# First version of a hand-synchronised DeepFM forward kernel: embedding gathers, split-float32r MLP and FM terms, pipelined over four batch tiles

A Trainium2 kernel in raw Bass, reviewed for correctness before it was run.

## The reference

~~~python
import numpy as np
import jax
import jax.numpy as jnp
def _softmax(x, axis=-1):
    return jax.nn.softmax(x, axis=axis)
def _gelu(x):
    return jax.nn.gelu(x, approximate=True)
def _silu(x):
    return jax.nn.silu(x)
def _sigmoid(x):
    return jax.nn.sigmoid(x)
def _layernorm(x, axis=-1, eps=1e-05):
    m = jnp.mean(x, axis=axis, keepdims=True)
    v = jnp.var(x, axis=axis, keepdims=True)
    return (x - m) / jnp.sqrt(v + eps)
def _scatter_add(tgt, idx, src, axis=0):
    return tgt.at[idx].add(src)
def _segment_sum(src, seg, n):
    return jax.ops.segment_sum(src, seg, n)
kernel_name = 'mk_rec_standalone_d1_rec_r8_82b683'
def setup_inputs(seed: int=0):
    np.random.seed(seed)
    _w = jnp.asarray
    def _rec_inputs():
        import jax
        import jax.numpy as jnp
        _rk = jax.random.key(seed)
        r_x_num = -0.00338568 + 1.0005 * jax.random.normal(jax.random.fold_in(_rk, 1), (512, 13), jnp.float32)
        r_x_cat = jnp.stack([jax.random.randint(jax.random.fold_in(jax.random.fold_in(_rk, 2), 0), (512,), 2, 12500, jnp.int32), jax.random.randint(jax.random.fold_in(jax.random.fold_in(_rk, 2), 1), (512,), 1, 99999, jnp.int32), jax.random.randint(jax.random.fold_in(jax.random.fold_in(_rk, 2), 2), (512,), 0, 12500, jnp.int32), jax.random.randint(jax.random.fold_in(jax.random.fold_in(_rk, 2), 3), (512,), 5, 12500, jnp.int32), jax.random.randint(jax.random.fold_in(jax.random.fold_in(_rk, 2), 4), (512,), 20, 99993, jnp.int32), jax.random.randint(jax.random.fold_in(jax.random.fold_in(_rk, 2), 5), (512,), 0, 99993, jnp.int32), jax.random.randint(jax.random.fold_in(jax.random.fold_in(_rk, 2), 6), (512,), 2, 99999, jnp.int32), jax.random.randint(jax.random.fold_in(jax.random.fold_in(_rk, 2), 7), (512,), 2, 99995, jnp.int32), jax.random.randint(jax.random.fold_in(jax.random.fold_in(_rk, 2), 8), (512,), 0, 99999, jnp.int32), jax.random.randint(jax.random.fold_in(jax.random.fold_in(_rk, 2), 9), (512,), 2, 99986, jnp.int32), jax.random.randint(jax.random.fold_in(jax.random.fold_in(_rk, 2), 10), (512,), 4, 99999, jnp.int32), jax.random.randint(jax.random.fold_in(jax.random.fold_in(_rk, 2), 11), (512,), 15, 99999, jnp.int32), jax.random.randint(jax.random.fold_in(jax.random.fold_in(_rk, 2), 12), (512,), 0, 99989, jnp.int32), jax.random.randint(jax.random.fold_in(jax.random.fold_in(_rk, 2), 13), (512,), 5, 99990, jnp.int32), jax.random.randint(jax.random.fold_in(jax.random.fold_in(_rk, 2), 14), (512,), 2, 99996, jnp.int32), jax.random.randint(jax.random.fold_in(jax.random.fold_in(_rk, 2), 15), (512,), 3, 99994, jnp.int32), jax.random.randint(jax.random.fold_in(jax.random.fold_in(_rk, 2), 16), (512,), 0, 99998, jnp.int32), jax.random.randint(jax.random.fold_in(jax.random.fold_in(_rk, 2), 17), (512,), 13, 99998, jnp.int32), jax.random.randint(jax.random.fold_in(jax.random.fold_in(_rk, 2), 18), (512,), 10, 12498, jnp.int32), jax.random.randint(jax.random.fold_in(jax.random.fold_in(_rk, 2), 19), (512,), 0, 99999, jnp.int32), jax.random.randint(jax.random.fold_in(jax.random.fold_in(_rk, 2), 20), (512,), 0, 99995, jnp.int32), jax.random.randint(jax.random.fold_in(jax.random.fold_in(_rk, 2), 21), (512,), 1, 99998, jnp.int32), jax.random.randint(jax.random.fold_in(jax.random.fold_in(_rk, 2), 22), (512,), 1, 99997, jnp.int32), jax.random.randint(jax.random.fold_in(jax.random.fold_in(_rk, 2), 23), (512,), 2, 99989, jnp.int32), jax.random.randint(jax.random.fold_in(jax.random.fold_in(_rk, 2), 24), (512,), 6, 12500, jnp.int32), jax.random.randint(jax.random.fold_in(jax.random.fold_in(_rk, 2), 25), (512,), 2, 99995, jnp.int32)], axis=1)
        return (r_x_num, r_x_cat)
    r_x_num, r_x_cat = _rec_inputs()
    def _L0_rec_setup():
        import jax, jax.numpy as jnp
        import numpy as np
        B = 2048
        N_NUM = 13
        N_FIELDS = 26
        VOCAB = 12500
        K = 64
        HIDDEN = [1024, 512, 256]
        DEEP_IN = N_NUM + N_FIELDS * K
        key = jax.random.key(seed)
        ks = jax.random.split(key, 16)
        x_num = jax.random.normal(ks[0], (B, N_NUM), dtype=jnp.float32)
        x_cat = jax.random.randint(ks[1], (B, N_FIELDS), 0, VOCAB, dtype=jnp.int32)
        bias = jnp.zeros((1,), dtype=jnp.float32)
        w_num = jax.random.normal(ks[2], (N_NUM, 1), dtype=jnp.float32) * 0.1
        lin_cat = jax.random.normal(ks[3], (N_FIELDS, VOCAB, 1), dtype=jnp.float32) * 0.01
        v_num = jax.random.normal(ks[4], (N_NUM, K), dtype=jnp.float32) * 0.01
        v_cat = jax.random.normal(ks[5], (N_FIELDS, VOCAB, K), dtype=jnp.float32) * 0.01
        W1 = jax.random.normal(ks[6], (DEEP_IN, HIDDEN[0]), dtype=jnp.float32) * (1.0 / np.sqrt(DEEP_IN))
        b1 = jnp.zeros((HIDDEN[0],), dtype=jnp.float32)
        W2 = jax.random.normal(ks[7], (HIDDEN[0], HIDDEN[1]), dtype=jnp.float32) * (1.0 / np.sqrt(HIDDEN[0]))
        b2 = jnp.zeros((HIDDEN[1],), dtype=jnp.float32)
        W3 = jax.random.normal(ks[8], (HIDDEN[1], HIDDEN[2]), dtype=jnp.float32) * (1.0 / np.sqrt(HIDDEN[1]))
        b3 = jnp.zeros((HIDDEN[2],), dtype=jnp.float32)
        Wo = jax.random.normal(ks[9], (HIDDEN[2], 1), dtype=jnp.float32) * (1.0 / np.sqrt(HIDDEN[2]))
        bo = jnp.zeros((1,), dtype=jnp.float32)
        return {'x_num': x_num, 'x_cat': x_cat, 'bias': bias, 'w_num': w_num, 'lin_cat': lin_cat, 'v_num': v_num, 'v_cat': v_cat, 'W1': W1, 'b1': b1, 'W2': W2, 'b2': b2, 'W3': W3, 'b3': b3, 'Wo': Wo, 'bo': bo}
    _L0_rec_all = _L0_rec_setup()
    _L0_rec_in = {k: v for k, v in _L0_rec_all.items() if k in ('bias', 'w_num', 'lin_cat', 'v_num', 'v_cat', 'W1', 'b1', 'W2', 'b2', 'W3', 'b3', 'Wo', 'bo')}
    del _L0_rec_all
    return {'r_x_num': r_x_num, 'r_x_cat': r_x_cat, 'L0_rec_bias': _L0_rec_in['bias'], 'L0_rec_w_num': _L0_rec_in['w_num'], 'L0_rec_lin_cat': _L0_rec_in['lin_cat'], 'L0_rec_v_num': _L0_rec_in['v_num'], 'L0_rec_v_cat': _L0_rec_in['v_cat'], 'L0_rec_W1': _L0_rec_in['W1'], 'L0_rec_b1': _L0_rec_in['b1'], 'L0_rec_W2': _L0_rec_in['W2'], 'L0_rec_b2': _L0_rec_in['b2'], 'L0_rec_W3': _L0_rec_in['W3'], 'L0_rec_b3': _L0_rec_in['b3'], 'L0_rec_Wo': _L0_rec_in['Wo'], 'L0_rec_bo': _L0_rec_in['bo']}
def reference(r_x_num, r_x_cat, L0_rec_bias, L0_rec_w_num, L0_rec_lin_cat, L0_rec_v_num, L0_rec_v_cat, L0_rec_W1, L0_rec_b1, L0_rec_W2, L0_rec_b2, L0_rec_W3, L0_rec_b3, L0_rec_Wo, L0_rec_bo):
    import jax
    import jax.numpy as jnp
    def _L0_rec_ref(x_num, x_cat, bias, w_num, lin_cat, v_num, v_cat, W1, b1, W2, b2, W3, b3, Wo, bo):
        import jax, jax.numpy as jnp
        import numpy as np
        B = 2048
        N_NUM = 13
        N_FIELDS = 26
        VOCAB = 12500
        K = 64
        HIDDEN = [1024, 512, 256]
        DEEP_IN = N_NUM + N_FIELDS * K
        fid = jnp.arange(N_FIELDS)[None, :]
        lin = bias + x_num @ w_num + lin_cat[fid, x_cat].sum(axis=1)
        vn = x_num[:, :, None] * v_num[None, :, :]
        vc = v_cat[fid, x_cat]
        v = jnp.concatenate([vn, vc], axis=1)
        sum_v = v.sum(axis=1)
        interactions = 0.5 * (sum_v * sum_v - (v * v).sum(axis=1)).sum(axis=1, keepdims=True)
        deep_in = jnp.concatenate([x_num, vc.reshape(vc.shape[0], -1)], axis=1)
        h = jax.nn.relu(deep_in @ W1 + b1)
        h = jax.nn.relu(h @ W2 + b2)
        h = jax.nn.relu(h @ W3 + b3)
        deep_out = h @ Wo + bo
        return lin + interactions + deep_out
    y = _L0_rec_ref(r_x_num, r_x_cat, L0_rec_bias, L0_rec_w_num, L0_rec_lin_cat, L0_rec_v_num, L0_rec_v_cat, L0_rec_W1, L0_rec_b1, L0_rec_W2, L0_rec_b2, L0_rec_W3, L0_rec_b3, L0_rec_Wo, L0_rec_bo)
    return y
_drawn_inputs = setup_inputs
def setup_inputs(seed=0):
    import zlib
    import numpy as np
    out = dict(_drawn_inputs(seed))
    spreads = {'L0_rec_b1': (0.0, 0.1), 'L0_rec_b2': (0.0, 0.1), 'L0_rec_b3': (0.0, 0.1)}
    factors = {}
    for name, (base, spread) in spreads.items():
        noise = np.random.default_rng([zlib.crc32(name.encode()), seed]).standard_normal(out[name].shape)
        drawn = base * np.exp(spread * noise) if base else spread * noise
        out[name] = jnp.asarray(drawn.astype(out[name].dtype))
    for name, factor in factors.items():
        out[name] = (out[name] * factor).astype(out[name].dtype)
    return out
~~~

## The kernel

A first version; none has passed the check yet.

The kernel computes the whole DeepFM score for 512 rows in four tiles of 128. It gathers 26 embedding rows per sample, forms the linear and pairwise terms on VectorE and ScalarE, and runs the three-layer MLP on TensorE. In the MLP each float32 operand is split into a float32r high part and low part, and three products per chunk recover near-float32 accuracy. Weights are loaded and split once during tile 0. The layer 2, layer 3 and output work of tile t-1 is then interleaved with the gathers and layer 1 of tile t, with hand-placed semaphores.

~~~python
from contextlib import ExitStack
import concourse.bass as bass
from concourse import mybir
P = 128
F32 = mybir.dt.float32
F32R = mybir.dt.float32r
I32 = mybir.dt.int32
ALU = mybir.AluOpType
ACT = mybir.ActivationFunctionType
AX = mybir.AxisListType
NUM = 13
FIELDS, VOCAB, K = 26, 12500, 64
ROW = K + 1
BATCH = 512
TILES = BATCH // P
H1, H2, H3 = 1024, 512, 256
CHUNKS = FIELDS * K // P
GROUPS = (CHUNKS + 1) // 2
HALF = 512
STACK = 32
NV = K + 2
W1_ITEMS, W2_ITEMS, W3_ITEMS = CHUNKS, (H1 // P) * H2 // H1, (H2 // P) * H3 // H1
W_ITEMS = W1_ITEMS + W2_ITEMS + W3_ITEMS
ITEMS = 2 + W_ITEMS
RING = 4
def fields_of(j):
    return 4 * j, min(4 * j + 4, FIELDS)
def chunks_of(j):
    return 2 * j, min(2 * j + 2, CHUNKS)
def x_slot(j):
    return 2 if j == GROUPS - 1 else j % 2
def items_in_group(j):
    cuts = [0, 4, 7, 10, 13, 16, W_ITEMS, W_ITEMS]
    return range(2 + cuts[j], 2 + cuts[j + 1])
def deepfm_kernel(nc, x_cat, table, x_rows, num_weights, num_vectors, biases, row_consts, weights, out):
    with ExitStack() as ctx:
        def sb(name, shape, dt=F32):
            return ctx.enter_context(nc.sbuf_tensor(name, shape, dt))
        def ps(name, shape):
            return ctx.enter_context(nc.psum_tensor(name, shape, F32))
        def sem(name):
            return ctx.enter_context(nc.semaphore(name))
        cat = sb("cat", [P, TILES, FIELDS], I32)
        wrap = sb("wrap", [P, TILES * FIELDS])
        field_base = sb("field_base", [P, TILES, FIELDS], I32)
        row_all = sb("row_all", [P, TILES + 1, FIELDS], I32)
        row_now = sb("row_now", [P, FIELDS], I32)
        g = sb("g", [P, CHUNKS, 2 * ROW])
        ident = sb("ident", [P, P])
        ones = sb("ones", [P, P], F32R)
        raw = sb("raw", [P, RING, H1])
        w_hi = sb("w_hi", [P, W_ITEMS, H1], F32R)
        w_lo = sb("w_lo", [P, W_ITEMS, H1], F32R)
        num_w = sb("num_w", [P, H1], F32R)
        vec_raw = sb("vec_raw", [P, NV])
        num_v = sb("num_v", [P, NV], F32R)
        bias_w = sb("bias_w", [P, HALF], F32R)
        consts = sb("consts", [P, H3 + 2])
        x_num_all = sb("x_num_all", [P, BATCH], F32R)
        x_num_now = sb("x_num_now", [P, P], F32R)
        x_sq = sb("x_sq", [STACK, BATCH])
        v_sq = sb("v_sq", [STACK, 1])
        x_hi = sb("x_hi", [P, 5, P], F32R)
        x_lo = sb("x_lo", [P, 5, P], F32R)
        h1t_hi = sb("h1t_hi", [P, H1 // P, P], F32R)
        h1t_lo = sb("h1t_lo", [P, H1 // P, P], F32R)
        h2t_hi = sb("h2t_hi", [P, H2 // P, P], F32R)
        h2t_lo = sb("h2t_lo", [P, H2 // P, P], F32R)
        junk_sq = sb("junk_sq", [P, 4 * K])
        junk_h3 = sb("junk_h3", [P, H3])
        junk_fm = sb("junk_fm", [P, K])
        field_sum = sb("field_sum", [P, GROUPS, ROW])
        sq_sum = sb("sq_sum", [P, GROUPS])
        num_terms = sb("num_terms", [P, TILES, NV + 2])
        lin_const = sb("lin_const", [P, 1])
        num_sq_half = sb("num_sq_half", [P, TILES])
        s_vec = sb("s_vec", [P, ROW])
        s_all = sb("s_all", [P, ROW])
        fm_a = sb("fm_a", [P, 1])
        fm_b = sb("fm_b", [P, 1])
        fm_c = sb("fm_c", [P, 1])
        fm = sb("fm", [P, 1])
        deep = sb("deep", [P, 1])
        result = sb("result", [P, 1])
        h1 = raw[:, 0, :]
        h2 = raw[:, 1, 0:H2]
        acc1 = [ps(f"acc1_{i}", [P, HALF]) for i in range(2)]
        xt_ps = [ps(f"xt_ps{i}", [P, HALF]) for i in range(2)]
        ht_ps = [ps(f"ht_ps{i}", [P, HALF]) for i in range(2)]
        acc2 = ps("acc2", [P, HALF])
        acc3 = ps("acc3", [P, HALF])
        cat_in = sem("cat_in")
        small_in = sem("small_in")
        raw_in = [sem(f"raw_in{s}") for s in range(RING)]
        rows_in = [sem(f"rows_in{j}") for j in range(GROUPS)]
        base_made = sem("base_made")
        consts_made = sem("consts_made")
        ident_made = sem("ident_made")
        index_step = sem("index_step")
        rows_ready = sem("rows_ready")
        hi_made = sem("hi_made")
        lo_made = sem("lo_made")
        squares_made = sem("squares_made")
        vec_made = sem("vec_made")
        num_ps = sem("num_ps")
        num_step = sem("num_step")
        x_num_ready = sem("x_num_ready")
        num_added = sem("num_added")
        xt_done = sem("xt_done")
        xhi_done = sem("xhi_done")
        xlo_done = sem("xlo_done")
        l1_done = sem("l1_done")
        l1_half0 = sem("l1_half0")
        squared = sem("squared")
        summed = sem("summed")
        relu1a = sem("relu1a")
        relu1b = sem("relu1b")
        h1t_done = sem("h1t_done")
        h1hi_done = sem("h1hi_done")
        h1lo_done = sem("h1lo_done")
        l2_done = sem("l2_done")
        relu2 = sem("relu2")
        h2t_done = sem("h2t_done")
        h2hi_done = sem("h2hi_done")
        h2lo_done = sem("h2lo_done")
        l3_done = sem("l3_done")
        fm_step = sem("fm_step")
        fm_done = sem("fm_done")
        deep_done = sem("deep_done")
        result_done = sem("result_done")
        stored = sem("stored")
        block = ctx.enter_context(nc.Block())
        def x_cols(j):
            c0, c1 = chunks_of(j)
            s = 2 * x_slot(j)
            return slice(s, s + c1 - c0)
        def embeddings(j):
            c0, c1 = chunks_of(j)
            return g[:, c0:c1, 1:1 + 2 * K]
        def linear(j):
            c0, c1 = chunks_of(j)
            return g[:, c0:c1, 0:2 * ROW:2 * ROW - 1]
        @block.sync
        def _(sp):
            sp.dma_start(cat[:, :, :], x_cat.rearrange("(t p) f -> p t f", p=P)).then_inc(cat_in, 16)
            for i in range(ITEMS):
                if i >= RING:
                    sp.wait_ge(hi_made, i - RING + 1)
                    sp.wait_ge(lo_made, i - RING + 1)
                slot = raw[:, i % RING, :]
                if i == 0:
                    sp.dma_start(slot, num_weights).then_inc(raw_in[0], 16)
                elif i == 1:
                    sp.dma_start(slot[:, 0:BATCH], x_rows).then_inc(raw_in[1], 16)
                    sp.dma_start(slot[:, BATCH:BATCH + HALF], biases).then_inc(raw_in[1], 16)
                else:
                    sp.dma_start(slot, weights[i - 2]).then_inc(raw_in[i % RING], 16)
            with sp.Fori(0, TILES) as t:
                sp.wait_ge(result_done, t + 1)
                sp.dma_start(out[bass.ds(t * P, P), :], result[:, :]).then_inc(stored, 16)
            sp.wait_ge(stored, 16 * TILES)
        @block.gpsimd
        def _(pool):
            pool.iota(field_base[:, :, :], [[0, TILES], [VOCAB, FIELDS]], base=0,
                      channel_multiplier=0).then_inc(base_made, 1)
            pool.memset(row_all[:, TILES, :], 0).then_inc(base_made, 1)
            pool.memset(ident[:, :], 0.0).then_inc(consts_made, 1)
            pool.wait_ge(consts_made, 1)
            pool.affine_select(out=ident[:, :], in_=ident[:, :], compare_op=ALU.not_equal, fill=1.0,
                               base=0, pattern=[[-1, P]], channel_multiplier=1).then_inc(ident_made, 1)
            def gathers(t, first):
                for j in range(GROUPS):
                    pool.wait_ge(rows_ready, t * GROUPS + j + 1)
                    if not first:
                        pool.wait_ge(xt_done, (t - 1) * GROUPS + j + 1)
                        pool.wait_ge(squared, (t - 1) * GROUPS + j + 1)
                        pool.wait_ge(summed, 2 * ((t - 1) * GROUPS + j + 1))
                    for f in range(*fields_of(j)):
                        pool.indirect_dma_start(
                            g[:, f // 2, (f % 2) * ROW:(f % 2 + 1) * ROW], None, table,
                            bass.IndirectOffsetOnAxis(row_now[:, f:f + 1], 0)).then_inc(rows_in[j], 16)
            gathers(0, True)
            with pool.Fori(1, TILES) as t:
                gathers(t, False)
        def rows_landed(eng, t, j):
            f0, f1 = fields_of(j)
            eng.wait_ge(rows_in[j], (t + 1) * 16 * (f1 - f0))
        def item_landed(eng, i):
            eng.wait_ge(raw_in[i % RING], 16 * (i // RING + 1 + (i % RING == 1)))
        @block.scalar
        def _(act):
            act.dma_start(vec_raw[:, :], num_vectors).then_inc(small_in, 16)
            act.dma_start(consts[:, :], row_consts).then_inc(small_in, 16)
            def high_part(i):
                item_landed(act, i)
                act.activation(w_hi[:, i - 2, :], raw[:, i % RING, :], ACT.Copy).then_inc(hi_made, 1)
            def num_now(t):
                act.activation(x_num_now[:, :], x_num_all[:, bass.ds(t * P, P)].bitcast(F32),
                               ACT.Copy).then_inc(x_num_ready, 1)
            item_landed(act, 0)
            act.activation(num_w[:, :], raw[:, 0, :], ACT.Copy).then_inc(hi_made, 1)
            item_landed(act, 1)
            act.activation(x_sq[:, :], raw[0:STACK, 1, 0:BATCH], ACT.Square).then_inc(squares_made, 1)
            act.wait_ge(small_in, 32)
            act.activation(junk_sq[0:STACK, 0:K], vec_raw[0:STACK, 0:K], ACT.Square,
                           accum_out=v_sq[:, :]).then_inc(squares_made, 1)
            act.activation(num_v[:, :], vec_raw[:, :], ACT.Copy).then_inc(squares_made, 1)
            act.activation(bias_w[:, :], raw[:, 1, BATCH:BATCH + HALF], ACT.Copy)\
               .then_inc(squares_made, 1)
            act.activation(x_num_all[:, :], raw[:, 1, 0:BATCH], ACT.Copy).then_inc(hi_made, 1)
            act.wait_ge(lo_made, 2)
            num_now(0)
            def group(t, j, first):
                n = t * GROUPS + j
                c0, c1 = chunks_of(j)
                width = (c1 - c0) * P
                if 2 <= j < GROUPS - 1:
                    act.wait_ge(l1_done, n - 1)
                elif not first:
                    act.wait_ge(l1_done, {0: n - 2, 1: n - 2, GROUPS - 1: n - GROUPS + 1}[j])
                act.wait_ge(xt_done, n + 1)
                act.activation(x_hi[:, x_cols(j), :], xt_ps[j % 2][:, 0:width], ACT.Copy)\
                   .then_inc(xhi_done, 1)
                f0, f1 = fields_of(j)
                rows_landed(act, t, j)
                if j == 0 and not first:
                    act.wait_ge(fm_done, t)
                act.activation(junk_sq[:, 0:(f1 - f0) * K], embeddings(j), ACT.Square,
                               accum_out=sq_sum[:, j:j + 1]).then_inc(squared, 1)
            def hidden1_high(t):
                for a in range(2):
                    act.wait_ge(h1t_done, 2 * t + a + 1)
                    act.activation(h1t_hi[:, 4 * a:4 * a + 4, :], ht_ps[a][:, :], ACT.Copy)\
                       .then_inc(h1hi_done, 1)
            def hidden2_relu(t):
                act.wait_ge(l2_done, t + 1)
                act.activation(h2, acc2[:, :], ACT.Relu).then_inc(relu2, 1)
            def hidden2_high(t):
                act.wait_ge(h2t_done, t + 1)
                act.activation(h2t_hi[:, :, :], ht_ps[0][:, :], ACT.Copy).then_inc(h2hi_done, 1)
            def finish_layer1(t, first):
                if first:
                    act.wait_ge(lo_made, ITEMS)
                act.wait_ge(l1_half0, t + 1)
                act.activation(h1[:, 0:HALF], acc1[0][:, :], ACT.Relu).then_inc(relu1a, 1)
            for j in range(GROUPS):
                for i in items_in_group(j):
                    high_part(i)
                group(0, j, True)
            finish_layer1(0, True)
            with act.Fori(1, TILES) as t:
                act.wait_ge(num_added, t)
                num_now(t)
                for j in range(GROUPS):
                    group(t, j, False)
                    if j == 0:
                        hidden1_high(t - 1)
                    if j == 2:
                        hidden2_relu(t - 1)
                    if j == 3:
                        hidden2_high(t - 1)
                finish_layer1(t, False)
            hidden1_high(TILES - 1)
            hidden2_relu(TILES - 1)
            hidden2_high(TILES - 1)
        @block.vector
        def _(dve):
            flat = cat[:, :, :].rearrange("p t f -> p (t f)")
            rows = row_all[:, 0:TILES, :].rearrange("p t f -> p (t f)")
            base = field_base[:, :, :].rearrange("p t f -> p (t f)")
            dve.wait_ge(cat_in, 16)
            dve.tensor_scalar(wrap[:, :], flat, 0.0, float(VOCAB), ALU.is_lt, ALU.mult)\
               .then_inc(index_step, 1)
            dve.wait_ge(index_step, 1)
            dve.tensor_tensor(wrap[:, :], wrap[:, :], flat, ALU.add).then_inc(index_step, 1)
            dve.wait_ge(index_step, 2)
            dve.tensor_scalar(wrap[:, :], wrap[:, :], 0.0, float(VOCAB - 1), ALU.max, ALU.min)\
               .then_inc(index_step, 1)
            dve.wait_ge(index_step, 3)
            dve.wait_ge(base_made, 2)
            dve.tensor_tensor(row_now[:, :], wrap[:, 0:FIELDS], base[:, 0:FIELDS], ALU.add)\
               .then_inc(rows_ready, GROUPS)
            dve.tensor_tensor(rows, wrap[:, :], base, ALU.add).then_inc(index_step, 1)
            dve.memset(ones[:, :].bitcast(F32), 1.0).then_inc(consts_made, 1)
            def low_rows(tile, source, lo, hi):
                part = tile[lo:hi, :]
                return dve.tensor_tensor(part, source[lo:hi, :], part.bitcast(F32), ALU.subtract)
            dve.wait_ge(hi_made, 1)
            low_rows(num_w, raw[:, 0, :], STACK, 2 * STACK)
            low_rows(num_w, raw[:, 0, :], 3 * STACK, P).then_inc(lo_made, 1)
            dve.wait_ge(squares_made, 4)
            low_rows(num_v, vec_raw, STACK, 2 * STACK)
            low_rows(num_v, vec_raw, 3 * STACK, P).then_inc(vec_made, 1)
            low_rows(bias_w, raw[:, 1, BATCH:BATCH + HALF], STACK, 2 * STACK)
            low_rows(bias_w, raw[:, 1, BATCH:BATCH + HALF], 3 * STACK, P).then_inc(vec_made, 1)
            dve.wait_ge(hi_made, 2)
            low_rows(x_num_all, raw[:, 1, 0:BATCH], 2 * STACK, P).then_inc(lo_made, 1)
            def low_part(i):
                dve.wait_ge(hi_made, i + 1)
                dve.tensor_tensor(w_lo[:, i - 2, :], raw[:, i % RING, :],
                                  w_hi[:, i - 2, :].bitcast(F32), ALU.subtract).then_inc(lo_made, 1)
            def numeric_terms():
                dve.wait_ge(num_ps, 1)
                dve.tensor_copy(num_terms[:, :, :],
                                acc3[:, 0:TILES * (NV + 2)].rearrange("p (t v) -> p t v", t=TILES))\
                   .then_inc(num_step, 1)
                dve.wait_ge(small_in, 32)
                dve.tensor_tensor(lin_const[:, :], consts[:, H3:H3 + 1], consts[:, H3 + 1:H3 + 2],
                                  ALU.add).then_inc(num_step, 1)
                dve.wait_ge(num_step, 2)
                dve.tensor_scalar(num_sq_half[:, :], num_terms[:, :, NV], -0.5, lin_const[:, :],
                                  ALU.mult, ALU.add).then_inc(num_step, 1)
                dve.wait_ge(num_step, 3)
                dve.tensor_tensor(num_terms[:, :, K], num_terms[:, :, K], num_sq_half[:, :],
                                  ALU.add).then_inc(num_step, 1)
            def group(t, j):
                n = t * GROUPS + j
                c0, c1 = chunks_of(j)
                width = (c1 - c0) * P
                f0, f1 = fields_of(j)
                dve.wait_ge(xhi_done, n + 1)
                dve.tensor_tensor(x_lo[:, x_cols(j), :],
                                  xt_ps[j % 2][:, 0:width].rearrange("p (c b) -> p c b", b=P),
                                  x_hi[:, x_cols(j), :].bitcast(F32), ALU.subtract).then_inc(xlo_done, 1)
                rows_landed(dve, t, j)
                dve.tensor_reduce(field_sum[:, j, 0:K],
                                  embeddings(j).rearrange("p c (a k) -> p k c a", a=2),
                                  AX.XY, ALU.add).then_inc(summed, 1)
                dve.tensor_reduce(field_sum[:, j, K:ROW], linear(j), AX.XY, ALU.add)\
                   .then_inc(summed, 1)
                dve.tensor_copy(row_now[:, f0:f1], row_all[:, t + 1, f0:f1]).then_inc(rows_ready, 1)
            def hidden1_low(t):
                for a in range(2):
                    dve.wait_ge(h1hi_done, 2 * t + a + 1)
                    dve.tensor_tensor(h1t_lo[:, 4 * a:4 * a + 4, :],
                                      ht_ps[a][:, :].rearrange("p (c b) -> p c b", b=P),
                                      h1t_hi[:, 4 * a:4 * a + 4, :].bitcast(F32), ALU.subtract)\
                       .then_inc(h1lo_done, 1)
            def hidden2_low(t):
                dve.wait_ge(h2hi_done, t + 1)
                dve.tensor_tensor(h2t_lo[:, :, :], ht_ps[0][:, :].rearrange("p (c b) -> p c b", b=P),
                                  h2t_hi[:, :, :].bitcast(F32), ALU.subtract).then_inc(h2lo_done, 1)
            def finish_tile(t, first):
                dve.wait_ge(l3_done, t + 1)
                dve.scalar_tensor_tensor(junk_h3[:, :], acc3[:, 0:H3], 0.0, consts[:, 0:H3],
                                         ALU.max, ALU.mult, accum_out=deep[:, :]).then_inc(deep_done, 1)
                dve.wait_ge(deep_done, t + 1)
                dve.wait_ge(fm_done, t + 1)
                if not first:
                    dve.wait_ge(stored, 16 * t)
                dve.tensor_tensor(result[:, :], deep[:, :], fm[:, :], ALU.add).then_inc(result_done, 1)
            def finish_layer1(t, first):
                dve.wait_ge(l1_done, (t + 1) * GROUPS)
                dve.tensor_scalar(h1[:, HALF:H1], acc1[1][:, :], 0.0, None, ALU.max).then_inc(relu1b, 1)
                dve.wait_ge(summed, 2 * (t + 1) * GROUPS)
                dve.tensor_reduce(s_vec[:, :], field_sum[:, :, :].rearrange("p j k -> p k j"), AX.X,
                                  ALU.add).then_inc(fm_step, 1)
                dve.wait_ge(fm_step, 5 * t + 1)
                dve.tensor_tensor(s_all[:, :], s_vec[:, :], num_terms[:, t, 0:ROW], ALU.add)\
                   .then_inc(fm_step, 1)
                dve.wait_ge(squared, (t + 1) * GROUPS)
                dve.tensor_reduce(fm_b[:, :], sq_sum[:, :], AX.X, ALU.add).then_inc(fm_step, 1)
                dve.wait_ge(fm_step, 5 * t + 3)
                dve.tensor_tensor_reduce(junk_fm[:, :], s_all[:, 0:K], s_all[:, 0:K], 0.5, 0.0,
                                         ALU.mult, ALU.add, fm_a[:, :]).then_inc(fm_step, 1)
                dve.scalar_tensor_tensor(fm_c[:, :], fm_b[:, :], -0.5, s_all[:, K:ROW],
                                         ALU.mult, ALU.add).then_inc(fm_step, 1)
                dve.wait_ge(fm_step, 5 * t + 5)
                dve.tensor_tensor(fm[:, :], fm_c[:, :], fm_a[:, :], ALU.add).then_inc(fm_done, 1)
            for j in range(GROUPS):
                for i in items_in_group(j):
                    low_part(i)
                if j == 1:
                    numeric_terms()
                group(0, j)
            dve.wait_ge(num_step, 4)
            finish_layer1(0, True)
            with dve.Fori(1, TILES) as t:
                for j in range(GROUPS):
                    group(t, j)
                    if j == 0:
                        hidden1_low(t - 1)
                    if j == 3:
                        hidden2_low(t - 1)
                    if j == 4:
                        finish_tile(t - 1, True)
                finish_layer1(t, False)
            hidden1_low(TILES - 1)
            hidden2_low(TILES - 1)
            finish_tile(TILES - 1, False)
        @block.tensor
        def _(pe):
            def numeric_terms():
                pe.wait_ge(lo_made, 2)
                pe.wait_ge(vec_made, 2)
                for t in range(TILES):
                    at = t * (NV + 2)
                    pe.matmul(acc3[:, at:at + NV], x_num_all[:, t * P:(t + 1) * P], num_v[:, :],
                              start=True, stop=True)
                    mm = pe.matmul(acc3[:, at + NV:at + NV + 1], x_sq[:, t * P:(t + 1) * P], v_sq[:, :],
                                   start=True, stop=True)
                mm.then_inc(num_ps, 1)
            def turn_rows(t, j, first):
                n = t * GROUPS + j
                if j >= 2:
                    pe.wait_ge(xlo_done, n - 1)
                elif not first:
                    pe.wait_ge(xlo_done, {0: n, 1: n - 2}[j])
                rows_landed(pe, t, j)
                for a, c in enumerate(range(*chunks_of(j))):
                    mm = pe.transpose(xt_ps[j % 2][:, a * P:(a + 1) * P], g[:, c, 1:1 + P],
                                      ident[:, :])
                mm.then_inc(xt_done, 1)
            def start_layer1(t, first):
                pe.wait_ge(x_num_ready, t + 1)
                if not first:
                    pe.wait_ge(relu1a, t)
                    pe.wait_ge(relu1b, t)
                for a in range(2):
                    mm = pe.matmul(acc1[a][:, :], x_num_now[:, :], num_w[:, a * HALF:(a + 1) * HALF],
                                   start=True, stop=False)
                mm.then_inc(num_added, 1)
            def layer1(t, j, first):
                n = t * GROUPS + j
                c0, c1 = chunks_of(j)
                if first:
                    pe.wait_ge(hi_made, 2 + c1)
                    pe.wait_ge(lo_made, 2 + c1)
                pe.wait_ge(xhi_done, n + 1)
                pe.wait_ge(xlo_done, n + 1)
                for c in range(c0, c1):
                    s = 2 * x_slot(j) + c - c0
                    for a in range(2):
                        w = slice(a * HALF, (a + 1) * HALF)
                        pe.matmul(acc1[a][:, :], x_hi[:, s, :], w_hi[:, c, w], start=False, stop=False)
                        pe.matmul(acc1[a][:, :], x_hi[:, s, :], w_lo[:, c, w], start=False, stop=False)
                        mm = pe.matmul(acc1[a][:, :], x_lo[:, s, :], w_hi[:, c, w], start=False,
                                       stop=(c == CHUNKS - 1))
                        if c == CHUNKS - 1 and a == 0:
                            mm.then_inc(l1_half0, 1)
                mm.then_inc(l1_done, 1)
            def turn_hidden1(t, first):
                for a, relu in enumerate((relu1a, relu1b)):
                    pe.wait_ge(relu, t + 1)
                    if a == 0:
                        if not first:
                            pe.wait_ge(h2lo_done, t)
                    elif not first:
                        pe.wait_ge(h1lo_done, 2 * t)
                    for c in range(4):
                        mm = pe.transpose(ht_ps[a][:, c * P:(c + 1) * P],
                                          h1[:, a * HALF + c * P:a * HALF + (c + 1) * P], ident[:, :])
                    mm.then_inc(h1t_done, 1)
            def layer2(t, half, first):
                if half == 0:
                    if not first:
                        pe.wait_ge(relu2, t)
                    pe.matmul(acc2[:, :], ones[0:2 * STACK, :], bias_w[0:2 * STACK, :],
                              start=True, stop=False)
                pe.wait_ge(h1hi_done, 2 * t + half + 1)
                pe.wait_ge(h1lo_done, 2 * t + half + 1)
                for c in range(4 * half, 4 * half + 4):
                    item, at = W1_ITEMS + c // 2, (c % 2) * H2
                    hi, lo = w_hi[:, item, at:at + H2], w_lo[:, item, at:at + H2]
                    pe.matmul(acc2[:, :], h1t_hi[:, c, :], hi, start=False, stop=False)
                    pe.matmul(acc2[:, :], h1t_hi[:, c, :], lo, start=False, stop=False)
                    mm = pe.matmul(acc2[:, :], h1t_lo[:, c, :], hi, start=False, stop=(c == 7))
                if half == 1:
                    mm.then_inc(l2_done, 1)
            def turn_hidden2(t):
                pe.wait_ge(relu2, t + 1)
                pe.wait_ge(h1lo_done, 2 * t + 1)
                for c in range(4):
                    mm = pe.transpose(ht_ps[0][:, c * P:(c + 1) * P], h2[:, c * P:(c + 1) * P],
                                      ident[:, :])
                mm.then_inc(h2t_done, 1)
            def layer3(t, first):
                if first:
                    pe.wait_ge(num_step, 1)
                else:
                    pe.wait_ge(deep_done, t)
                pe.matmul(acc3[:, 0:H3], ones[2 * STACK:P, :], bias_w[2 * STACK:P, 0:H3],
                          start=True, stop=False)
                pe.wait_ge(h2hi_done, t + 1)
                pe.wait_ge(h2lo_done, t + 1)
                for c in range(4):
                    hi = w_hi[:, W1_ITEMS + W2_ITEMS, c * H3:(c + 1) * H3]
                    lo = w_lo[:, W1_ITEMS + W2_ITEMS, c * H3:(c + 1) * H3]
                    pe.matmul(acc3[:, 0:H3], h2t_hi[:, c, :], hi, start=False, stop=False)
                    pe.matmul(acc3[:, 0:H3], h2t_hi[:, c, :], lo, start=False, stop=False)
                    mm = pe.matmul(acc3[:, 0:H3], h2t_lo[:, c, :], hi, start=False, stop=(c == 3))
                mm.then_inc(l3_done, 1)
            pe.wait_ge(ident_made, 1)
            pe.wait_ge(consts_made, 2)
            numeric_terms()
            for j in range(GROUPS):
                turn_rows(0, j, True)
                if j == 0:
                    start_layer1(0, True)
                layer1(0, j, True)
            pe.wait_ge(hi_made, ITEMS)
            pe.wait_ge(lo_made, ITEMS)
            with pe.Fori(1, TILES) as t:
                for j in range(GROUPS):
                    turn_rows(t, j, False)
                    if j == 0:
                        start_layer1(t, False)
                        turn_hidden1(t - 1, False)
                    if j == 1:
                        layer2(t - 1, 0, False)
                    if j == 2:
                        layer2(t - 1, 1, False)
                    if j == 3:
                        turn_hidden2(t - 1)
                    if j == 4:
                        layer3(t - 1, False)
                    layer1(t, j, False)
            turn_hidden1(TILES - 1, False)
            layer2(TILES - 1, 0, False)
            layer2(TILES - 1, 1, False)
            turn_hidden2(TILES - 1)
            layer3(TILES - 1, False)
def kernel(r_x_num, r_x_cat, L0_rec_bias, L0_rec_w_num, L0_rec_lin_cat, L0_rec_v_num, L0_rec_v_cat,
           L0_rec_W1, L0_rec_b1, L0_rec_W2, L0_rec_b2, L0_rec_W3, L0_rec_b3, L0_rec_Wo, L0_rec_bo):
    import numpy as np
    import concourse.bacc as bacc
    from concourse.bass_utils import run_bass_kernel_spmd
    f32 = np.float32
    x_num, x_cat = np.asarray(r_x_num), np.ascontiguousarray(r_x_cat)
    W1, W2, W3 = np.asarray(L0_rec_W1), np.asarray(L0_rec_W2), np.asarray(L0_rec_W3)
    v_cat, lin_cat = np.asarray(L0_rec_v_cat), np.asarray(L0_rec_lin_cat)
    table = np.empty((FIELDS, VOCAB, ROW), f32)
    table[0::2, :, 1:], table[0::2, :, :1] = v_cat[0::2], lin_cat[0::2]
    table[1::2, :, :K], table[1::2, :, K:] = v_cat[1::2], lin_cat[1::2]
    table = table.reshape(FIELDS * VOCAB, ROW)
    x_rows = np.zeros((4, STACK, BATCH), f32)
    x_rows[:, :NUM] = x_num.T
    x_rows[:, NUM] = 1.0
    num_weights = np.zeros((4, STACK, H1), f32)
    num_weights[:, :NUM] = W1[:NUM]
    num_weights[:, NUM] = np.asarray(L0_rec_b1)
    num_vectors = np.zeros((4, STACK, NV), f32)
    num_vectors[:, :NUM, :K] = np.asarray(L0_rec_v_num)
    num_vectors[:, :NUM, K:K + 1] = np.asarray(L0_rec_w_num)
    biases = np.zeros((4, STACK, HALF), f32)
    biases[0:2, 0, :H2] = np.asarray(L0_rec_b2)
    biases[2:4, 0, :H3] = np.asarray(L0_rec_b3)
    row_consts = np.empty((P, H3 + 2), f32)
    row_consts[:, :H3] = np.asarray(L0_rec_Wo)[:, 0]
    row_consts[:, H3] = np.asarray(L0_rec_bias)
    row_consts[:, H3 + 1] = np.asarray(L0_rec_bo)
    weights = np.concatenate([
        W1[NUM:].reshape(W1_ITEMS, P, H1),
        W2.reshape(W2_ITEMS, 2, P, H2).transpose(0, 2, 1, 3).reshape(W2_ITEMS, P, H1),
        W3.reshape(W3_ITEMS, 4, P, H3).transpose(0, 2, 1, 3).reshape(W3_ITEMS, P, H1)])
    arrays = {"x_cat": x_cat, "table": table, "x_rows": x_rows.reshape(P, BATCH),
              "num_weights": num_weights.reshape(P, H1), "num_vectors": num_vectors.reshape(P, NV),
              "biases": biases.reshape(P, HALF), "row_consts": row_consts, "weights": weights}
    nc = bacc.Bacc("TRN2", target_bir_lowering=False, num_devices=1)
    args = [nc.dram_tensor(f"in_{name}", a.shape, mybir.dt.from_np(a.dtype), kind="ExternalInput").ap()
            for name, a in arrays.items()]
    out = nc.dram_tensor("out", (BATCH, 1), F32, kind="ExternalOutput").ap()
    deepfm_kernel(nc, *args, out)
    r = run_bass_kernel_spmd(nc, [{f"in_{name}": a for name, a in arrays.items()}], core_ids=[0])
    return r.results[0]["out"]
~~~

## The check

The check is the build for the chip, then a run in the instruction-level simulator with its race detector on. The run must end, and the outputs must be finite and agree with the reference within bounds. The ways it can end:

A. it passes
B. a data race: two accesses to the same memory (SBUF, PSUM or DRAM) that nothing orders, a PSUM bank conflict among them
C. a semaphore race: a wait that different increments can meet, or an increment or clear that is not ordered with a wait and can change what the wait sees
D. deadlock or hang: instructions wait on each other for ever, whether the build finds the cycle, the simulator stops, or the run times out
E. NaN or inf turns up in an output or on the way
F. wrong values: finite, but they differ from the reference by more than the check allows
G. a read of memory that was never written or still holds another tile's data, or an access out of bounds
H. the build refuses the kernel: no space, an operand or instruction that the hardware rules do not allow, or a check of the builder such as low-precision accumulation
I. the chip stops the program with an error

## The review, before the run

**Output path (least trust).** `result` is one [128,1] buffer for all four tiles.
- DVE writes it in `finish_tile`. SP reads it with `sp.dma_start(out[bass.ds(t * P, P), :], result[:, :]).then_inc(stored, 16)`.
- The guard for reuse is `if not first: dve.wait_ge(stored, 16 * t)`.
- The loop calls `finish_tile(t - 1, True)` for trips 1, 2 and 3, so tiles 0, 1 and 2 all skip that guard. Only `finish_tile(TILES - 1, False)` waits, for 48.
- Tile 1's write therefore needs only `l3_done`, `deep_done` and `fm_done`, none of which descends from SP's store of `result`. Tile 2's write against tile 1's store is the same.
- SP does not wait on `stored` until after its loop. The Trainium skill, "DMA: Bandwidth & Descriptors", makes the full completion count the proof that a transfer is finished.
- The values probably survive, because a tile of work lies between the two, but nothing orders the accesses. Every sibling call (`layer3(t - 1, False)`, `turn_hidden1(t - 1, False)`) passes False and accepts a trivial wait at tile 0.

**`consts_made`.** Pool's `memset(ident)` and DVE's `memset(ones)` both increment it, and Pool does `wait_ge(consts_made, 1)`. DVE's increment follows `base_made` 2, which Pool raises before the ident memset, so either increment could meet that wait. In time Pool wins, because DVE also waits for the index load. A strict semaphore check could object early in the run. PE's wait for 2 is sound.

**acc3 padding.** Each tile occupies NV+2 = 68 columns. The matmuls write 0..65 and 66. `tensor_copy(num_terms[:, :, :], acc3[:, 0:TILES * (NV + 2)]...)` also reads columns 67, 135, 203 and 271, which were never written. No later read takes them, so the result stays finite. A check on every read or intermediate value would stop here.

**Checked and found safe.**
- Weight ring: item i waits for hi/lo count i-3, which covers item i-4. Slot 1's double load is counted by `(i % RING == 1)`: 32, then 48.
- `h1` and `h2` alias raw slots 0 and 1. ACT waits `lo_made` 20; DVE waits `l1_done` 7, which PE raises after waiting for `xlo_done` 7, and that DVE increment comes after DVE's read of item 16.
- Gathers: `rows_ready` starts at 7 and gains one per group, against waits of 7t+j+1. `g` is reused only after `xt_done`, `squared` and `summed`. `row_now` is rewritten after `rows_landed`. The extra `row_all` slot is zeroed.
- `row_all` has no direct wait on `index_step` 4. The later `consts_made` increment reaches DVE again through PE and ACT, given in-order DVE completion.
- `xt_ps`: bank 0 is reused at j=0 after `xlo_done` n and bank 1 at j=1 after n-2. Both cover the last user.
- `x_hi` slots: `l1_done` n-1, n-2 and n-6 match the previous users. `x_lo` follows through `xhi_done`.
- `acc1` restarts after `relu1a` and `relu1b`; `acc2` after `relu2`; `acc3` after `deep_done`. The numeric copy precedes layer 3 by DVE order and `xlo_done`.
- `ht_ps[0]` alternates between hidden 1 and hidden 2 under `h2lo_done` and `h1lo_done`.
- FM steps: five increments per tile, with waits 5t+1, 5t+3 and 5t+5. `sq_sum` reuse waits `fm_done`.
- Deadlock: following j=0..6 on PE, ACT and DVE, each wait is fed by an earlier step.
- Layout: even and odd field rows put `lin` at columns 0 and 129. The W2 and W3 repacking matches `c // 2` and `c * H3`.
- Numerics: clamping to VOCAB-1 matches the reference's indexing, and the high/low stacks cover all four products of the numeric features.
- Space: about 209,000 bytes per partition against the about 208 KiB in the Trainium skill, "SBUF — State Buffer". PSUM uses all eight banks.

**Build doubts.** These are the float32 `memset` through a bitcast into a float32r matmul operand, `then_inc(rows_ready, GROUPS)` of 7 on a compute instruction, and activations whose input and output differ in rank. None is plainly illegal.

Chances: A 4%, B 47%, C 17%, D 2%, E 8%, F 2%, G 8%, H 11%, I 1%.

Forecast: B

## The result

The version failed with a semaphore race.

~~~text
SemaphoreRace: DVE (I-580) increments semaphore 114:consts_made from 1 to 2 and is not ordered after Pool (I-130)'s wait for it >= 1, which can be met by Pool (I-126) (incremented it to 1) and also by this update: on hardware the wait may pass after either.
~~~

## The repair

A later version passed the same check. Against the failing version:

~~~diff
--- before.py
+++ after.py
@@ -94,7 +94,8 @@
         raw_in = [sem(f"raw_in{s}") for s in range(RING)]
         rows_in = [sem(f"rows_in{j}") for j in range(GROUPS)]
         base_made = sem("base_made")
-        consts_made = sem("consts_made")
+        zeros_made = sem("zeros_made")
+        ones_made = sem("ones_made")
         ident_made = sem("ident_made")
         index_step = sem("index_step")
         rows_ready = sem("rows_ready")
@@ -164,14 +165,14 @@
             pool.iota(field_base[:, :, :], [[0, TILES], [VOCAB, FIELDS]], base=0,
                       channel_multiplier=0).then_inc(base_made, 1)
             pool.memset(row_all[:, TILES, :], 0).then_inc(base_made, 1)
-            pool.memset(ident[:, :], 0.0).then_inc(consts_made, 1)
-            pool.wait_ge(consts_made, 1)
+            pool.memset(ident[:, :], 0.0).then_inc(zeros_made, 1)
+            pool.wait_ge(zeros_made, 1)
             pool.affine_select(out=ident[:, :], in_=ident[:, :], compare_op=ALU.not_equal, fill=1.0,
                                base=0, pattern=[[-1, P]], channel_multiplier=1).then_inc(ident_made, 1)
-            def gathers(t, first):
+            for t in range(TILES):
                 for j in range(GROUPS):
                     pool.wait_ge(rows_ready, t * GROUPS + j + 1)
-                    if not first:
+                    if t > 0:
                         pool.wait_ge(xt_done, (t - 1) * GROUPS + j + 1)
                         pool.wait_ge(squared, (t - 1) * GROUPS + j + 1)
                         pool.wait_ge(summed, 2 * ((t - 1) * GROUPS + j + 1))
@@ -179,9 +180,6 @@
                         pool.indirect_dma_start(
                             g[:, f // 2, (f % 2) * ROW:(f % 2 + 1) * ROW], None, table,
                             bass.IndirectOffsetOnAxis(row_now[:, f:f + 1], 0)).then_inc(rows_in[j], 16)
-            gathers(0, True)
-            with pool.Fori(1, TILES) as t:
-                gathers(t, False)
         def rows_landed(eng, t, j):
             f0, f1 = fields_of(j)
             eng.wait_ge(rows_in[j], (t + 1) * 16 * (f1 - f0))
@@ -225,6 +223,10 @@
                 rows_landed(act, t, j)
                 if j == 0 and not first:
                     act.wait_ge(fm_done, t)
+                if j == 0 and first:
+                    act.wait_ge(squares_made, 2)
+                else:
+                    act.wait_ge(squared, n)
                 act.activation(junk_sq[:, 0:(f1 - f0) * K], embeddings(j), ACT.Square,
                                accum_out=sq_sum[:, j:j + 1]).then_inc(squared, 1)
             def hidden1_high(t):
@@ -281,7 +283,7 @@
             dve.tensor_tensor(row_now[:, :], wrap[:, 0:FIELDS], base[:, 0:FIELDS], ALU.add)\
                .then_inc(rows_ready, GROUPS)
             dve.tensor_tensor(rows, wrap[:, :], base, ALU.add).then_inc(index_step, 1)
-            dve.memset(ones[:, :].bitcast(F32), 1.0).then_inc(consts_made, 1)
+            dve.memset(ones[:, :].bitcast(F32), 1.0).then_inc(ones_made, 1)
             def low_rows(tile, source, lo, hi):
                 part = tile[lo:hi, :]
                 return dve.tensor_tensor(part, source[lo:hi, :], part.bitcast(F32), ALU.subtract)
@@ -301,8 +303,8 @@
                                   w_hi[:, i - 2, :].bitcast(F32), ALU.subtract).then_inc(lo_made, 1)
             def numeric_terms():
                 dve.wait_ge(num_ps, 1)
-                dve.tensor_copy(num_terms[:, :, :],
-                                acc3[:, 0:TILES * (NV + 2)].rearrange("p (t v) -> p t v", t=TILES))\
+                terms = acc3[:, 0:TILES * (NV + 2)].rearrange("p (t v) -> p t v", t=TILES)
+                dve.tensor_copy(num_terms[:, :, 0:NV + 1], terms[:, :, 0:NV + 1])\
                    .then_inc(num_step, 1)
                 dve.wait_ge(small_in, 32)
                 dve.tensor_tensor(lin_const[:, :], consts[:, H3:H3 + 1], consts[:, H3 + 1:H3 + 2],
@@ -340,14 +342,13 @@
                 dve.wait_ge(h2hi_done, t + 1)
                 dve.tensor_tensor(h2t_lo[:, :, :], ht_ps[0][:, :].rearrange("p (c b) -> p c b", b=P),
                                   h2t_hi[:, :, :].bitcast(F32), ALU.subtract).then_inc(h2lo_done, 1)
-            def finish_tile(t, first):
+            def finish_tile(t):
                 dve.wait_ge(l3_done, t + 1)
                 dve.scalar_tensor_tensor(junk_h3[:, :], acc3[:, 0:H3], 0.0, consts[:, 0:H3],
                                          ALU.max, ALU.mult, accum_out=deep[:, :]).then_inc(deep_done, 1)
                 dve.wait_ge(deep_done, t + 1)
                 dve.wait_ge(fm_done, t + 1)
-                if not first:
-                    dve.wait_ge(stored, 16 * t)
+                dve.wait_ge(stored, 16 * t)
                 dve.tensor_tensor(result[:, :], deep[:, :], fm[:, :], ALU.add).then_inc(result_done, 1)
             def finish_layer1(t, first):
                 dve.wait_ge(l1_done, (t + 1) * GROUPS)
@@ -383,11 +384,11 @@
                     if j == 3:
                         hidden2_low(t - 1)
                     if j == 4:
-                        finish_tile(t - 1, True)
+                        finish_tile(t - 1)
                 finish_layer1(t, False)
             hidden1_low(TILES - 1)
             hidden2_low(TILES - 1)
-            finish_tile(TILES - 1, False)
+            finish_tile(TILES - 1)
         @block.tensor
         def _(pe):
             def numeric_terms():
@@ -491,7 +492,7 @@
                     mm = pe.matmul(acc3[:, 0:H3], h2t_lo[:, c, :], hi, start=False, stop=(c == 3))
                 mm.then_inc(l3_done, 1)
             pe.wait_ge(ident_made, 1)
-            pe.wait_ge(consts_made, 2)
+            pe.wait_ge(ones_made, 1)
             numeric_terms()
             for j in range(GROUPS):
                 turn_rows(0, j, True)
~~~

## Why

**The fault.** One semaphore, `consts_made`, has two producers on two engines, and one wait accepts either of them. The lines are:

- Pool: `pool.memset(ident[:, :], 0.0).then_inc(consts_made, 1)`
- Pool: `pool.wait_ge(consts_made, 1)`
- DVE: `dve.memset(ones[:, :].bitcast(F32), 1.0).then_inc(consts_made, 1)`

Pool's wait is meant to say that `ident` has been zeroed before `affine_select` reads it. What it actually says is that one of two memsets has finished.

**What orders the two increments.** DVE reaches its memset after `dve.wait_ge(cat_in, 16)` and `dve.wait_ge(base_made, 2)`. Pool brings `base_made` to 2 with the `row_all` memset, which stands before the `ident` memset in code. DVE's increment is therefore ordered after the `row_all` memset, but not after the `ident` memset and not after Pool's wait. Nothing between those points runs from Pool to DVE.

**How the message comes about.** Each engine has only one instruction that increments `consts_made`, so Pool (I-126) is the `ident` memset and DVE (I-580) is the `ones` memset. In the simulated run Pool came first and took the count from 0 to 1, and DVE then took it from 1 to 2. The tool found DVE's increment "not ordered after Pool (I-130)'s wait". With the order reversed, DVE alone would have met the wait.

PE's `pe.wait_ge(consts_made, 2)` is not at fault. There are only two increments, so a count of 2 needs both.

**What cures it.** The repair splits the semaphore. `zeros_made` is incremented only by the `ident` memset and awaited only by Pool. `ones_made` is incremented only by the `ones` memset, and PE waits for it with `pe.wait_ge(ones_made, 1)`. PE still learns of the zeroing through `pe.wait_ge(ident_made, 1)`, which follows `affine_select`. This is a cure and does not merely silence the check: Pool's wait now has exactly one increment that can meet it.

**What has nothing to do with the message:**

- the unconditional `dve.wait_ge(stored, 16 * t)` in `finish_tile`;
- the copy of only `NV + 1` columns into `num_terms`;
- the new ACT waits on `squares_made` and `squared` before the Square that writes `junk_sq`;
- the replacement of Pool's `Fori` by a Python loop.

**What is not settled.** The failing run reported this fault and no other, and the later version passed with all the changes together. No run separates them. Whether any of the other four was needed to pass is not shown, nor why Pool's loop was unrolled. From the code, the missing `stored` wait did leave the rewrite of `result` for tiles 1 and 2 unordered against the preceding store. No run above shows the checker reporting it.

## On a chip

Harm is possible in principle but looks unlikely: the wait would pass early only if DVE finished its two index adds and the `ones` memset before Pool finished one memset. Even then, the Trainium skill, "GPSIMD Engine Reference", has each Pool core working on its own 16 partitions and warns of stale reads where a different core wrote them, while the `ident` memset and `affine_select` cover the same partitions. This rests on that page and the code; whether `affine_select` keeps strictly to that partition split is not stated, and no chip run is shown.

## The review in hindsight

The review named the cause and chose another letter. It wrote of `consts_made` that "either increment could meet that wait", and that "A strict semaphore check could object early in the run." That is the substance of the tool's message, and also the first clause of option C. Between those two remarks it discounted the finding with "In time Pool wins, because DVE also waits for the index load."

That step replaced ordering with timing. Pool did win in the simulated run, and the report came all the same.

The question was also which fault comes first. The `consts_made` increments stand in the setup code, before `numeric_terms` on PE. The `result` reuse that the review put first cannot occur until tile 1 reaches `finish_tile`. With both suspicions left open, position alone favoured C over B, if the check stops at the first fault it meets.

One smaller gap: the review did not discuss the repeated ACT writes to `junk_sq`, which the repair now orders. No run shows that they would have been reported.

## What to carry to other kernels

For every wait below a semaphore's final count, list all increments of that semaphore on all engines, and check that each one not meant to meet the wait is ordered after it, or after the increments that are meant to meet it (the `hi_made` counter of the passing version, raised by ACT alone, rests on the second). That one engine is expected to arrive first is no answer: the checker here reported the race in a run where the intended increment did arrive first. Where two engines each signal a setup step, give each step its own semaphore. When several faults look open, place them in execution order before deciding which one shows first.
